# A change to a kernel

A Trainium2 kernel in raw Bass. Each change is traced through the code before it is run; then its result is given, and at the end why.

## The inputs

From the reference program:

~~~python
kernel_name = 'mk_audio_tower_d1_tok_audfeat1024_r4_80f5b6'
~~~

The reference program's inputs, by name, type and shape:

~~~text
x: float32 [32, 256, 256]
L0_tok_h0: float32 [8]
L0_attn_W: float32 [768, 256]
L0_attn_b: float32 [768]
L0_ffn_w1: float32 [1024, 256]
L0_ffn_conv_w: float32 [1024, 1, 3]
L0_ffn_conv_b: float32 [1024]
L0_ffn_w2: float32 [256, 1024]
~~~

## The kernel

This version passes the check below. Parts that the changes do not touch are left out, as marked.

~~~python
from contextlib import ExitStack
import concourse.bass as bass
from concourse import mybir
F32 = mybir.dt.float32
BF16 = mybir.dt.bfloat16
ALU = mybir.AluOpType
ACT = mybir.ActivationFunctionType
AX_X = mybir.AxisListType.X
P = 128
B, N, C = 32, 256, 256
L1, T = 131, 69
TAPS = 8
NH, HS = 16, 16
F = 1024
CK, FK = C // P, F // P
GB = 4
NG = B // GB
W = GB * T
HB = 4
VW = 32
PARTS = ((0, 0), (0, 1), (0, 2), (1, 0), (1, 1), (2, 0))
KS = len(PARTS) * HS
KM = KS + 3
MAGIC = 12582912.0
EPS = 1e-5
XR = 2 * GB
RES = 4
def build(nc, x, h0, attn_wT, bqk, bv, w1T, w2T, conv_w, conv_b, taps_at, ident, mask_q, mask_k, out):
    with ExitStack() as ctx:
        def sb(name, shape, dt=F32):
            return ctx.enter_context(nc.sbuf_tensor(name, shape, dt))
        def sem(name):
            return ctx.enter_context(nc.semaphore(name))
# ... lines 34 to 36 left out
        TT = sb("TT", [P, 2, T])
# ... lines 38 to 49 left out
        idm = sb("idm", [P, T], BF16)
        mq = sb("mq", [P, HB * T], BF16)
        mk = sb("mk", [P, HB * T], BF16)
        ones = sb("ones", [P, P])
        wsum = sb("wsum", [P, 2])
        wmean = sb("wmean", [P, 2])
        wscale = sb("wscale", [P, 2])
        half = sb("half", [T, GB])
        xin = sb("xin", [P, XR, 2, C])
        y = sb("y", [T, 2, GB, C])
        y_st = sb("y_st", [T, GB, 6])
        y_mv = sb("y_mv", [T, GB, 2])
        y_ve = sb("y_ve", [T, GB])
        y_rs = sb("y_rs", [T, GB])
        xn = sb("xn", [T, GB, C])
        xT = sb("xT", [P, CK, W])
        qkf = sb("qkf", [P, 4, W])
        qkr = sb("qkr", [P, 4, W])
        part = [sb(f"part{i}", [P, 4, W], BF16) for i in range(3)]
        q6 = sb("q6", [KM, 2, NH, W], BF16)
        k6 = sb("k6", [KM, 2, NH, W], BF16)
        v = sb("v", [T, 2, GB, NH, VW])
        mx = sb("mx", [T, NH, GB])
        mxr = sb("mxr", [T, NH, GB])
        mp = sb("mp", [T, 3, NH * GB], BF16)
        mT = sb("mT", [NH * GB, 3, T], BF16)
        pT = sb("pT", [T, 2, NH, T])
        oT = sb("oT", [P, NH // 4, T])
        rinv = sb("rinv", [T, NH])
        att = sb("att", [T, GB, C])
        h1 = sb("h1", [T, 2, GB, C])
        h_st = sb("h_st", [T, GB, 6])
        h_mv = sb("h_mv", [T, GB, 2])
        h_ve = sb("h_ve", [T, GB])
        h_rs = sb("h_rs", [T, GB])
        x2 = sb("x2", [T, GB, C])
        am = sb("am", [T, GB])
        amc = sb("amc", [T, GB])
        asc = sb("asc", [T, GB])
# ... lines 89 to 109 left out
        pair = [ctx.enter_context(nc.psum_tensor(f"pair{i}", [P, 2, 512], F32)) for i in range(4)]
        bank = [pair[i // 2][:, i % 2] for i in range(8)]
        parts_dram = nc.dram_tensor("parts_dram", (2, 3, 4, P, W), BF16, kind="Internal").ap()
        max_dram = nc.dram_tensor("max_dram", (2, 3, NH * GB, T), BF16, kind="Internal").ap()
# ... lines 114 to 119 left out
        c_zero = sem("c_zero")
# ... lines 121 to 126 left out
        c_bq = sem("c_bq")
# ... lines 128 to 144 left out
        qk_f = sem("qk_f")
# ... lines 146 to 152 left out
        v_done = sem("v_done")
        s_pe = sem("s_pe")
        s_max = sem("s_max")
# ... lines 156 to 160 left out
        st_pe = sem("st_pe")
# ... lines 162 to 197 left out
        res_done = sem("res_done")
        out_saved = sem("out_saved")
        x_in = [sem(f"x_in{i}") for i in range(XR)]
        def wait(eng, name, value):
            if not isinstance(value, int) or value > 0:
                eng.wait_ge(name, value)
        def steps(eng, step):
            for s in range(3):
                step(s, s % 2)
            with eng.Fori(0, (NG - 4) // 2) as r:
                step(2 * r + 3, 1, True)
                step(2 * r + 4, 0, True)
            for s in range(NG - 1, NG + 2):
                step(s, s % 2)
        def has(s, mid):
            return (True, True, True) if mid else (s < NG, 1 <= s <= NG, s >= 2)
        block = ctx.enter_context(nc.Block())
        @block.sync
        def _(sp):
            def load_x(g, par):
                for j in range(GB):
                    k = GB * par + j
                    sp.dma_start(xin[:, k], x[GB * g + j].rearrange("(p c) d -> p c d", c=2)).then_inc(x_in[k], 16)
            sp.dma_start(h0_b[:], h0[None, :].broadcast_to((P, TAPS))).then_inc(c_small, 16)
            sp.dma_start(at_sb[:], taps_at).then_inc(c_small, 16)
            load_x(0, 0)
            sp.dma_start(idf[:], ident).then_inc(c_ident, 16)
            sp.dma_start(wT[:], attn_wT.rearrange("(c p) n -> p c n", p=P)).then_inc(c_attn, 16)
            sp.dma_start(bqk_sb[:], bqk).then_inc(c_attn, 16)
            sp.dma_start(bv_b[:], bv[None, :].broadcast_to((T, C))).then_inc(c_attn, 16)
            sp.dma_start(stage_m[:, 0], mask_q).then_inc(c_attn, 16)
            sp.dma_start(stage_m[:, 1], mask_k).then_inc(c_attn, 16)
            load_x(1, 1)
            sp.dma_start(w1_raw[:], w1T.rearrange("(c p) n -> p c n", p=P)).then_inc(c_w1, 16)
            sp.dma_start(cw[:], conv_w).then_inc(c_w1, 16)
            sp.dma_start(cb[:], conv_b).then_inc(c_w1, 16)
            sp.dma_start(w2_raw[:], w2T.rearrange("(c p) n -> p c n", p=P)).then_inc(c_w2, 16)
            def step(s, par, mid=False):
                front, attend, ffn = has(s, mid)
                if (mid or 1 <= s < NG - 1):
                    wait(sp, y_pe, GB * s)
                    load_x(s + 1, 1 - par)
                if attend:
                    wait(sp, mT_done, s)
                    sp.dma_start(max_dram[1 - par].rearrange("i h t -> h i t"), mT[:]).then_inc(m_saved, 16)
                    wait(sp, m_saved, 16 * s)
                    sp.dma_start(q6[KS:KM, 1 - par].rearrange("i h w -> i (h w)"),
                                 max_dram[1 - par].rearrange("i h t -> i (h t)")).then_inc(m_rows, 16)
                if front:
                    for n, ready in enumerate((part_1, part_2, part_3)):
                        wait(sp, ready, s + 1)
                        sp.dma_start(parts_dram[par, n].rearrange("m p w -> p m w"), part[n][:]).then_inc(parts_saved, 16)
                        wait(sp, parts_saved, 48 * s + 16 * (n + 1))
                        for r6, ab in enumerate(PARTS):
                            for i, dst in enumerate((q6, k6)):
                                if ab[i] == n:
                                    src = parts_dram[par, n, 2 * i:2 * i + 2].rearrange("m (h d) w -> d (m h) w", d=HS)
                                    sp.dma_start(dst[HS * r6:HS * (r6 + 1), par], src).then_inc(q_stacked, 16)
                if ffn:
                    wait(sp, res_done, GB * (s - 1))
                    sp.dma_start(out[bass.ds(GB * (s - 2), GB)].rearrange("b t c -> t b c") if mid else
                                 out[GB * (s - 2):GB * (s - 1)].rearrange("b t c -> t b c"),
                                 res[:]).then_inc(out_saved, 16)
            steps(sp, step)
            wait(sp, out_saved, 16 * NG)
        @block.tensor
        def _(pe):
            wait(pe, c_filt, TAPS)
            for c in range(2):
                pe.matmul(bank[2 + c][:, 0:T], filt[:, c:N:2], filt[:, N:N + T], start=True, stop=False)
                pe.matmul(bank[2 + c][:, 0:T], filt[0:L1 - P, N + T + c:2 * N + T:2],
                          filt[0:L1 - P, 2 * N + T:2 * N + 2 * T], start=False, stop=True).then_inc(c_TT_pe, 1)
            wait(pe, c_TT, 2)
            wait(pe, c_ident, 16)
            wait(pe, c_idb, 2)
            wait(pe, c_ones, 1)
            def tokens(g, par, j):
                pe.wait_ge(x_in[GB * par + j], 8 * (g - par) + 16)
                if j == 0:
                    wait(pe, v_done, GB * g)
                    wait(pe, o_att, GB * (g - 1))
                if j == 1:
                    wait(pe, qk_f, 4 * g)
                    wait(pe, oT_done, GB * (g - 1))
                if j >= 2:
                    wait(pe, y_kept, GB * g + j - 1)
                for c in range(2):
                    mm = pe.matmul(bank[j % 2][0:T, 0:C], TT[:, c], xin[:, GB * par + j, c], start=c == 0, stop=c == 1)
                mm.then_inc(y_pe, 1)
            def turn_xn(g, h):
                wait(pe, xn_done, GB * g + 2 * h + 2)
                wait(pe, y_kept, GB * (g + 1))
                for jj in range(2):
                    for c in range(CK):
                        at = (jj * CK + c) * T
                        mm = pe.transpose(bank[h][:, at:at + T], xn[:, 2 * h + jj, c * P:(c + 1) * P], idf[0:T, 0:T])
                mm.then_inc(xT_pe, 1)
            def scores_t(g, par, j):
                for u in range(2):
                    wait(pe, p_done, 8 * g + 2 * j + u - 1)
                    if j == 0 and u == 0:
                        wait(pe, s_max, 8 * (g + 1))
                        wait(pe, mT_done, g + 1)
                        wait(pe, m_rows, 16 * (g + 1))
                    score_unit(g, par, j, u, k6, q6, KM, mk, st_pe)
            def score_unit(g, par, j, u, left, right, rows, mask, done):
                for hb in range(2):
                    bk = pair[1 + u][:, hb]
                    pe.matmul(bk[0:T, 0:HB * T], idm[:], mask[:], start=True, stop=False, skip_group_check=True)
                    for i in range(HB):
                        h = 8 * u + HB * hb + i
                        mm = pe.matmul(bk[0:T, i * T:(i + 1) * T], left[0:rows, par, h, j * T:(j + 1) * T],
                                       right[0:rows, par, h, j * T:(j + 1) * T], start=False, stop=i == HB - 1,
                                       skip_group_check=True)
                mm.then_inc(done, 1)
            def values(g, par, j, qk_so_far):
                wait(pe, p_done, 8 * g + 2 * j + 2)
                wait(pe, oT_done, GB * g + j)
                wait(pe, qk_f, qk_so_far)
                for h in range(NH):
                    q = h % 4
                    mm = pe.matmul(bank[1][VW * q:VW * (q + 1), (h // 4) * T:(h // 4 + 1) * T], v[:, par, j, h],
                                   pT[:, j % 2, h], start=True, stop=True, tile_position=(0, VW * q))
                mm.then_inc(oT_pe, 1)
            def turn_o(g, j, v_so_far):
                wait(pe, oT_done, GB * g + j + 1)
                wait(pe, o_att, GB * g + j)
                wait(pe, v_done, v_so_far)
                for i in range(NH // 4):
                    mm = pe.transpose(bank[0][0:T, i * P:(i + 1) * P], oT[:, i], idf[:])
                mm.then_inc(o_pe, 1)
            def turn_xq(g):
                wait(pe, xq_done, g + 1)
                wait(pe, res_done, GB * g)
                bk = bank[6].bitcast(BF16)
                for j in range(GB):
                    for c in range(CK):
                        at = (j * CK + c) * (T + 1)
                        mm = pe.transpose(bk[:, at:at + T], xq[:, j, c * P:(c + 1) * P], idb[0:T, 0:T])
                mm.then_inc(xqT_pe, 1)
            def spread_rb(g):
                wait(pe, dg_done, g + 1)
                pe.matmul(bank[7][:, 0:W], ones[0:T, :], dg[:].rearrange("p b t -> p (b t)"),
                          start=True, stop=True).then_inc(rb_pe, 1)
            def project(g, m):
                if m == 0:
                    wait(pe, xT_done, 2 * g + 2)
                if m > 0:
                    wait(pe, qk_f, 4 * g + m)
                for c in range(CK):
                    mm = pe.matmul(bank[1][:, 0:W], wT[:, c, m * P:(m + 1) * P], xT[:, c], start=c == 0, stop=c == 1)
                mm.then_inc(qk_pe, 1)
                if m > 0:
                    wait(pe, v_done, GB * g + m)
                for c in range(CK):
                    mm = pe.matmul(bank[0][0:T, 0:C], xT[:, c, m * T:(m + 1) * T], wT[:, c, 2 * C:3 * C],
                                   start=c == 0, stop=c == 1)
                mm.then_inc(v_pe, 1)
            def scores(g, par, j, u):
                wait(pe, s_max, 8 * g + 2 * j + u - 1)
                if j == 0 and u == 0:
                    wait(pe, q_stacked, 16 * 2 * len(PARTS) * (g + 1))
                    wait(pe, p_done, 8 * g)
                score_unit(g, par, j, u, q6, k6, KS, mq, s_pe)
            def turn_m(g):
                wait(pe, m_parts, 4 * (g + 1))
                wait(pe, s_max, 8 * (g + 1))
                pe.sem_inc(passed, 1)
                bk = bank[4].bitcast(BF16)
                for i in range(3):
                    mm = pe.transpose(bk[0:NH * GB, i * (T + 1):i * (T + 1) + T], mp[:, i], idb[0:T, 0:T])
                mm.then_inc(mT_pe, 1)
            def hidden(g, m):
                if m == 0:
                    wait(pe, xqT_done, g + 1)
                if m == 1:
                    wait(pe, rb_done, g + 1)
                if m >= 2:
                    wait(pe, hid_done, FK * g + m - 1)
                for c in range(CK):
                    mm = pe.matmul(bank[6 + m % 2][:, 0:W], w1q[:, c, m * P:(m + 1) * P], xqT[:, c], start=c == 0, stop=c == 1)
                mm.then_inc(f1_pe, 1)
            def turn_amx(g):
                wait(pe, amx_done, g + 1)
                wait(pe, hid_done, FK * (g + 1))
                for j in range(GB):
                    mm = pe.transpose(bank[6][0:T, j * P:(j + 1) * P], amx[:, j * T:(j + 1) * T], idf[:])
                mm.then_inc(amxT_pe, 1)
            def spread_s2(g):
                wait(pe, f_scale, 5 * (g + 1))
                pe.matmul(bank[7][:, 0:W], ones[0:T, :], dg2[:].rearrange("p b t -> p (b t)"),
                          start=True, stop=True).then_inc(s2_pe, 1)
            def down(g, j):
                if j == 0 or j == 2:
                    wait(pe, hq_done, 2 * g + j // 2 + 1)
                if j == 1:
                    wait(pe, hq_done, 2 * g + 2)
                if j >= 2:
                    wait(pe, res_done, GB * g + j - 1)
                for m in range(FK):
                    mm = pe.matmul(bank[6 + j % 2][0:T, 0:C], hq[:, m, j * T:(j + 1) * T], w2q[:, m], start=m == 0, stop=m == FK - 1)
                mm.then_inc(f2_pe, 1)
            def step(s, par, mid=False):
                front, attend, ffn = has(s, mid)
                a, d, e = s, s - 1, s - 2
                if front:
                    for j in range(GB):
                        tokens(a, par, j)
                for m in range(FK):
                    if attend:
                        scores(d, 1 - par, m // 2, m % 2)
                    if front and m == FK - 3:
                        turn_xn(a, 0)
                        turn_xn(a, 1)
                if not mid and s == 0:
                    wait(pe, c_attn, 80)
                if ffn:
                    turn_xq(e)
                    spread_rb(e)
                if not mid and s == 2:
                    wait(pe, c_w1q, 3)
                if ffn:
                    hidden(e, 0)
                for m in range(1, FK + 1):
                    if ffn and m < FK:
                        hidden(e, m)
                    if front and m % 3 == 1 and m < 4 * 3:
                        project(a, m // 3)
                    if attend and m == 2:
                        turn_m(d)
                if not mid and s == 1:
                    wait(pe, c_wabs, 2)
                    pe.matmul(bank[6][:, 0:2], ones[:], wsum[:], start=True, stop=True).then_inc(c_wsum, 1)
                if not mid and s == 2:
                    wait(pe, c_w2q, 3)
                if attend:
                    scores_t(d, 1 - par, 0)
                if front:
                    project(a, 3)
                if ffn:
                    turn_amx(e)
                for j in range(1, GB + 2):
                    if attend and j < GB:
                        scores_t(d, 1 - par, j)
                    if attend and 1 <= j <= GB:
                        values(d, 1 - par, j - 1, 4 * (a + 1) if front else 4 * NG)
                    if ffn and j == 1:
                        spread_s2(e)
                    if attend and j >= 2:
                        turn_o(d, j - 2, GB * (a + 1) if front else GB * NG)
                    if ffn and j >= 4:
                        down(e, j - 4)
                for j in range(2, GB):
# ... lines 451 to 454 left out
        def _(act):
            wait(act, c_TT_pe, 2)
            for c in range(2):
                act.copy(TT[:, c], bank[2 + c][:, 0:T]).then_inc(c_TT, 1)
            def keep_y(a, ap_, j):
                wait(act, y_pe, GB * a + j + 1)
                if j == 0:
                    wait(act, h1_done, GB * (a - 1))
                act.copy(y[:, ap_, j], bank[j % 2][0:T, 0:C]).then_inc(y_kept, 1)
            def keep_xT(a, h):
                wait(act, xT_pe, 2 * a + h + 1)
                if h == 0:
                    wait(act, v_pe, GB * a)
                src = bank[h][:, 0:2 * CK * T].rearrange("p (b c t) -> p c b t", c=CK, t=T)
                dst = xT[:, :, 2 * h * T:2 * (h + 1) * T].rearrange("p c (b t) -> p c b t", t=T)
                act.copy(dst, src).then_inc(xT_done, 1)
            def keep_xq(e):
                wait(act, xqT_pe, e + 1)
                wait(act, f1_pe, FK * e)
                src = bank[6].bitcast(BF16)[:, 0:GB * CK * (T + 1)].rearrange("p (b c t) -> p c b t", c=CK, t=T + 1)[:, :, :, 0:T]
                for c in range(CK):
                    ins = act.copy(xqT[:, c].rearrange("p (b t) -> p b t", t=T), src[:, c])
                ins.then_inc(xqT_done, 1)
                wait(act, rb_pe, e + 1)
                wait(act, hid_done, FK * e)
                act.copy(rb[:], bank[7][:, 0:W]).then_inc(rb_done, 1)
            def conv(e, m):
                wait(act, hid_done, FK * e + m + 1)
                if m == 0:
                    wait(act, hq_done, 2 * e)
                    wait(act, cv_right, FK * e)
                if m >= RES:
                    wait(act, cv_right, FK * e + m - RES + 1)
                k = m % RES
                h_in = hid[:, k].rearrange("p b t -> p (b t)")
                act.activation(sl[:, m], h_in, ACT.Identity, bias=cb[:, m:m + 1],
                               scale=cw[:, m, 1:2]).then_inc(cv_mid, 1)
                act.activation(rt[:, k].rearrange("p b t -> p (b t)"), h_in, ACT.Copy, scale=cw[:, m, 2:3]).then_inc(rt_done, 1)
            def silu_table(e):
                wait(act, table, e)
                act.activation(unused[:], idf[0:1, 0:1], ACT.Silu).then_inc(table, 1)
            def silu(e, half_):
                wait(act, cv_right, FK * e + FK // 2 * (half_ + 1))
                cs = slice(FK // 2 * half_, FK // 2 * (half_ + 1))
                act.activation(sl[:, cs], sl[:, cs], ACT.Silu).then_inc(sl_done, 1)
            def keep_m(d):
                wait(act, mT_pe, d + 1)
                wait(act, m_saved, 16 * d)
                act.copy(mT[:], bank[4].bitcast(BF16)[0:NH * GB, 0:3 * (T + 1)].rearrange("p (i t) -> p i t", t=T + 1)[:, :, 0:T]).then_inc(mT_done, 1)
            def keep_qkv(a, ap_, m):
                wait(act, qk_pe, 4 * a + m + 1)
                if m == 0:
                    wait(act, part_3, a)
                    wait(act, rest_1, a)
                act.activation(qkf[:, m], bank[1][:, 0:W], ACT.Identity, bias=bqk_sc[:, m:m + 1],
                               scale=0.25 if m < 2 else 1.0).then_inc(qk_f, 1)
                wait(act, v_pe, GB * a + m + 1)
                if m == 0:
                    wait(act, oT_pe, GB * (a - 1))
                act.copy(v[:, ap_, m, :, 0:HS], bank[0][0:T, 0:C].rearrange("p (h d) -> p h d", d=HS)).then_inc(v_done, 1)
            def exponentials(d, j):
                for u in range(2):
                    wait(act, st_pe, 8 * d + 2 * j + u + 1)
                    if u == 0:
                        wait(act, oT_pe, GB * d + j - 1)
                    act.activation(pT[:, j % 2, 8 * u:8 * u + 2 * HB].rearrange("p (k h) t -> p k (h t)", k=2),
                                   pair[1 + u][0:T, :, 0:HB * T], ACT.Exp).then_inc(p_done, 1)
            def keep_o(d, j):
                wait(act, oT_pe, GB * d + j + 1)
                wait(act, o_pe, GB * d + j)
                act.copy(oT[:].rearrange("p a t -> p (a t)"), bank[1][:, 0:W]).then_inc(oT_done, 1)
            def sum_weights():
                scratch = sl[:].rearrange("p a t -> p (a t)")[:, 0:CK * F]
                wait(act, c_w1, 48)
                act.activation(scratch, w1_raw[:].rearrange("p c n -> p (c n)"), ACT.Abs, accum_out=wsum[:, 0:1]).then_inc(c_wabs, 1)
                wait(act, c_w2, 16)
                wait(act, c_wabs, 1)
                act.activation(scratch, w2_raw[:].rearrange("p c n -> p (c n)"), ACT.Abs, accum_out=wsum[:, 1:2]).then_inc(c_wabs, 1)
            def step(s, par, mid=False):
                front, attend, ffn = has(s, mid)
                a, d, e = s, s - 1, s - 2
                if front:
                    for j in range(GB):
                        keep_y(a, par, j)
                    keep_xT(a, 0)
                    keep_xT(a, 1)
                if ffn:
                    keep_xq(e)
                if not mid and s == 0:
                    wait(act, c_bq, 1)
                    wait(act, c_zero, 4)
                for m in range(FK):
                    if ffn:
                        conv(e, m)
                    if front and m % 3 == 1:
                        keep_qkv(a, par, m // 3)
                    if attend and m == 2:
                        keep_m(d)
                if ffn:
                    silu_table(e)
                if front:
                    keep_qkv(a, par, 3)
                if ffn:
                    silu(e, 0)
                    silu(e, 1)
                if not mid and s == 0:
                    sum_weights()
                if attend:
                    for j in range(GB + 1):
                        if j < GB:
                            exponentials(d, j)
                        if j >= 1:
                            keep_o(d, j - 1)
            steps(act, step)
        @block.vector
        def _(dve):
            wait(dve, c_small, 32)
            for t in range(TAPS):
                if t:
                    wait(dve, c_filt, t)
                dst = hit if t else filt[:]
                ins = dve.tensor_scalar(dst, at_sb[:], float(t), h0_b[:, t:t + 1], ALU.is_equal, ALU.mult)
                if t:
                    ins.then_inc(c_hit, 1)
                    wait(dve, c_hit, t)
                    dve.tensor_tensor(filt[:], filt[:], hit, ALU.add).then_inc(c_filt, 1)
                else:
                    ins.then_inc(c_filt, 1)
            wait(dve, c_ident, 16)
# ... lines 584 to 587 left out
            dve.tensor_copy(mq[:], stage_m[:, 0]).then_inc(c_mask, 1)
            dve.tensor_copy(mk[:], stage_m[:, 1]).then_inc(c_mask, 1)
            dve.tensor_scalar(bqk_sc[:, 0:2], bqk_sb[:, 0:2], 0.25, None, ALU.mult)
            dve.tensor_copy(bqk_sc[:, 2:4], bqk_sb[:, 2:4]).then_inc(c_bq, 1)
            def front_stats(g, par, j):
                wait(dve, y_kept, GB * g + j + 1)
                wait(dve, y_mean, GB * (g - 1) + j + 1)
                dve.bn_stats(y_st[:, j], y[:, par, j]).then_inc(y_stat, 1)
            def front_means(g, h):
                wait(dve, y_stat, GB * g + 2 * h + 2)
                wait(dve, xn_done, GB * g)
                dve.sem_inc(passed, 1)
                for j in range(2 * h, 2 * h + 2):
                    dve.bn_aggr(y_mv[:, j], y_st[:, j]).then_inc(y_mean, 1)
            def front_norm(g, par, h):
                wait(dve, y_rstd, 2 * g + h + 1)
                if h == 0:
                    wait(dve, xT_pe, 2 * g)
                for j in range(2 * h, 2 * h + 2):
                    dve.tensor_scalar(xn[:, j], y[:, par, j], y_mv[:, j, 0:1], y_rs[:, j:j + 1],
                                      ALU.subtract, ALU.mult).then_inc(xn_done, 1)
            def attend_out(g, par, j):
                wait(dve, o_pe, GB * g + j + 1)
                o = bank[0][0:T, :].rearrange("p (h w) -> p h w", w=VW)
                wait(dve, o_att, GB * g + j)
                dve.reciprocal(rinv[:], o[:, :, HS]).then_inc(o_rinv, 1)
                wait(dve, o_rinv, GB * g + j + 1)
                wait(dve, h1_done, GB * (g - 1) + j + 1)
                dve.tensor_tensor(att[:, j].rearrange("p (h d) -> p h d", d=HS), o[:, :, 0:HS],
                                  rinv[:].unsqueeze(2).broadcast_to((T, NH, HS)), ALU.mult).then_inc(o_att, 1)
            def attend_stats(g, par, j):
                wait(dve, h1_done, GB * g + j + 1)
                wait(dve, h_mean, GB * (g - 1) + j + 1)
                dve.bn_stats(h_st[:, j], h1[:, par, j]).then_inc(h_stat, 1)
            def attend_means(g):
                wait(dve, h_stat, GB * (g + 1))
                wait(dve, x2_done, GB * g)
                dve.sem_inc(passed, 1)
                for j in range(GB):
                    dve.bn_aggr(h_mv[:, j], h_st[:, j]).then_inc(h_mean, 1)
            def attend_norm(g, par):
                wait(dve, h_rstd, g + 1)
                wait(dve, xs_done, GB * g)
                for j in range(GB):
                    dve.tensor_scalar(x2[:, j], h1[:, par, j], h_mv[:, j, 0:1], h_rs[:, j:j + 1],
                                      ALU.subtract, ALU.mult).then_inc(x2_done, 1)
            def largest(g):
                wait(dve, x2_done, GB * (g + 1))
                wait(dve, a_scale, 4 * g)
                dve.tensor_reduce(am[:], x2[:], AX_X, ALU.max, apply_absolute_value=True).then_inc(x2_max, 1)
            def scales(g):
                wait(dve, x2_max, g + 1)
                dve.tensor_scalar(amc[:], am[:], EPS, None, ALU.max).then_inc(a_scale, 1)
                wait(dve, a_scale, 4 * g + 1)
                dve.reciprocal(ars[:], amc[:]).then_inc(a_scale, 1)
                dve.tensor_scalar(arw[:], amc[:], 1.0 / 127.0, wmean[0:T, 0:1], ALU.mult, ALU.mult).then_inc(a_scale, 1)
                wait(dve, a_scale, 4 * g + 2)
                wait(dve, xs_done, GB * g)
                dve.tensor_scalar(asc[:], ars[:], 127.0, None, ALU.mult).then_inc(a_scale, 1)
                wait(dve, a_scale, 4 * g + 3)
                wait(dve, rb_pe, g)
                dve.tensor_tensor(dg[:], idf[0:T, 0:T].unsqueeze(1).broadcast_to((T, GB, T)),
                                  arw[:].unsqueeze(2).broadcast_to((T, GB, T)), ALU.mult).then_inc(dg_done, 1)
            def attend_round(g):
                wait(dve, xs_done, GB * (g + 1))
                wait(dve, xqT_pe, g)
                dve.tensor_scalar(xq[:], xs[:], MAGIC, None, ALU.subtract).then_inc(xq_done, 1)
            def split_1(g):
                wait(dve, qk_f, 4 * (g + 1))
                wait(dve, parts_saved, 48 * g)
                dve.tensor_copy(part[0][:], qkf[:]).then_inc(part_1, 1)
            def split_2(g):
                wait(dve, rest_1, g + 1)
                wait(dve, parts_saved, 48 * g)
                dve.tensor_copy(part[1][:], qkr[:]).then_inc(part_2, 1)
            def maxima(g, j, u):
                wait(dve, s_pe, 8 * g + 2 * j + u + 1)
                if j == 0 and u == 0:
                    wait(dve, m_parts, 4 * g)
                dve.tensor_reduce(mx[:, 8 * u:8 * u + 2 * HB, j].rearrange("p (k h) -> p k h", k=2),
                                  pair[1 + u][0:T, :, 0:HB * T].rearrange("p k (h t) -> p k h t", t=T),
                                  AX_X, ALU.max).then_inc(s_max, 1)
            def max_parts(g):
                m = mx[:].rearrange("p h b -> p (h b)")
                r = mxr[:].rearrange("p h b -> p (h b)")
                wait(dve, s_max, 8 * (g + 1))
                wait(dve, mT_pe, g)
                dve.tensor_scalar(mp[:, 0], m, -1.0, None, ALU.mult).then_inc(m_parts, 1)
                wait(dve, m_parts, 4 * g + 1)
                dve.scalar_tensor_tensor(out=r, in0=m, scalar=-1.0, in1=mp[:, 0], op0=ALU.mult, op1=ALU.subtract).then_inc(m_parts, 1)
                wait(dve, m_parts, 4 * g + 2)
                dve.tensor_copy(mp[:, 1], r).then_inc(m_parts, 1)
                wait(dve, m_parts, 4 * g + 3)
                dve.tensor_tensor(mp[:, 2], r, mp[:, 1], ALU.subtract).then_inc(m_parts, 1)
            def dequant(g, m):
                k = m % RES
                wait(dve, f1_pe, FK * g + m + 1)
                if m == 0:
                    wait(dve, rb_done, g + 1)
                    wait(dve, cv_right, FK * g)
                if m >= RES:
                    wait(dve, cv_right, FK * g + m - RES + 1)
                dve.tensor_tensor(hid[:, k].rearrange("p b t -> p (b t)"), bank[6 + m % 2][:, 0:W], rb[:], ALU.mult).then_inc(hid_done, 1)
            def left_tap(g, m):
                k = m % RES
                wait(dve, cv_mid, FK * g + m + 1)
                c = sl[:, m].rearrange("p (b t) -> p b t", t=T)
                dve.scalar_tensor_tensor(out=c[:, :, 1:T], in0=hid[:, k, :, 0:T - 1], scalar=cw[:, m, 0:1],
                                         in1=c[:, :, 1:T], op0=ALU.mult, op1=ALU.add).then_inc(cv_left, 1)
            def chunk_max(g):
                wait(dve, sl_done, 2 * (g + 1))
                wait(dve, amxT_pe, g)
                dve.tensor_reduce(amx[:], sl[:].rearrange("p m t -> p t m"), AX_X, ALU.max, apply_absolute_value=True).then_inc(amx_done, 1)
            def ffn_scale(g):
                wait(dve, amxT_pe, g + 1)
                wait(dve, f_scale, 5 * g)
                dve.tensor_reduce(a2[:], bank[6][0:T, 0:GB * P].rearrange("p (b n) -> p b n", n=P), AX_X, ALU.max).then_inc(f_scale, 1)
                wait(dve, f_scale, 5 * g + 1)
                dve.tensor_scalar(a2c[:], a2[:], EPS, None, ALU.max).then_inc(f_scale, 1)
                wait(dve, f_scale, 5 * g + 2)
                dve.reciprocal(a2r[:], a2c[:]).then_inc(f_scale, 1)
                wait(dve, res_done, GB * g)
                dve.tensor_scalar(a2w[:], a2c[:], 1.0 / 127.0, wmean[0:T, 1:2], ALU.mult, ALU.mult).then_inc(f_scale, 1)
                wait(dve, f_scale, 5 * g + 3)
                wait(dve, s2_pe, g)
                dve.scalar_tensor_tensor(out=dg2[:], in0=idf[0:T, 0:T].unsqueeze(1).broadcast_to((T, GB, T)), scalar=127.0,
                                         in1=a2r[:].unsqueeze(2).broadcast_to((T, GB, T)), op0=ALU.mult,
                                         op1=ALU.mult).then_inc(f_scale, 1)
            def ffn_round(g, h):
                two = slice(2 * h * T, 2 * (h + 1) * T)
                if h == 0:
                    wait(dve, s2_pe, g + 1)
                    wait(dve, amx_done, g + 1)
                    wait(dve, f2_pe, GB * g)
                dve.tensor_tensor(sl[:, :, two], sl[:, :, two], bank[7][:, two].unsqueeze(1).broadcast_to((P, FK, 2 * T)),
                                  ALU.mult).then_inc(u_done, 1)
                wait(dve, u_done, 2 * g + h + 1)
                dve.tensor_scalar(hq[:, :, two], sl[:, :, two], MAGIC, MAGIC, ALU.add, ALU.subtract).then_inc(hq_done, 1)
            def result(g, par, j):
                wait(dve, f2_pe, GB * g + j + 1)
                if j == 0:
                    wait(dve, f_scale, 5 * (g + 1))
                    wait(dve, out_saved, 16 * g)
                dve.scalar_tensor_tensor(out=res[:, j], in0=bank[6 + j % 2][0:T, 0:C], scalar=a2w[:, j:j + 1],
                                         in1=h1[:, par, j], op0=ALU.mult, op1=ALU.add).then_inc(res_done, 1)
            def quant_weights():
                wait(dve, c_wsum, 1)
                dve.tensor_scalar(wmean[:], bank[6][:, 0:2], 1.0 / (C * F), EPS, ALU.mult, ALU.max).then_inc(c_wmean, 1)
                wait(dve, c_wmean, 1)
                dve.reciprocal(wscale[:], wmean[:]).then_inc(c_wmean, 1)
                wait(dve, c_wmean, 2)
                for i, (raw, q, done) in enumerate(((w1_raw, w1q, c_w1q), (w2_raw, w2q, c_w2q))):
                    dve.tensor_scalar(raw[:], raw[:], wscale[:, i:i + 1], MAGIC, ALU.mult, ALU.add).then_inc(done, 1)
                    wait(dve, done, 1)
                    dve.tensor_scalar(raw[:], raw[:], MAGIC, 1.0, ALU.subtract, ALU.min).then_inc(done, 1)
                    wait(dve, done, 2)
                    dve.tensor_scalar(q[:], raw[:], -1.0, None, ALU.max).then_inc(done, 1)
            def step(s, par, mid=False):
                front, attend, ffn = has(s, mid)
                a, d, e = s, s - 1, s - 2
                if front:
                    front_stats(a, par, 0)
                    front_stats(a, par, 1)
                if ffn:
                    attend_norm(e, par)
                if attend:
                    maxima(d, 0, 0)
                if ffn:
                    largest(e)
                if front:
                    front_means(a, 0)
                if attend:
                    maxima(d, 0, 1)
                if front:
                    front_stats(a, par, 2)
                    front_stats(a, par, 3)
                    front_means(a, 1)
                if ffn:
                    scales(e)
                if attend:
                    maxima(d, 1, 0)
                if front:
                    front_norm(a, par, 0)
                if attend:
                    maxima(d, 1, 1)
                if front:
                    front_norm(a, par, 1)
                for n in range(4, FK):
                    if attend:
                        maxima(d, n // 2, n % 2)
                    if ffn and n == 4:
                        attend_round(e)
                for m in range(FK + 1):
                    if ffn and m < FK:
                        dequant(e, m)
                    if attend and m == 0:
                        max_parts(d)
                    if ffn and m >= 1:
                        left_tap(e, m - 1)
                if ffn:
                    chunk_max(e)
                if front:
                    split_1(a)
                if ffn:
                    ffn_scale(e)
                if front:
                    split_2(a)
                if attend:
                    attend_out(d, 1 - par, 0)
                if ffn:
                    ffn_round(e, 0)
                if attend:
                    attend_out(d, 1 - par, 1)
                    attend_stats(d, 1 - par, 0)
                if ffn:
                    ffn_round(e, 1)
                if not mid and s == 1:
                    quant_weights()
                for j in range(2, GB):
                    if attend:
                        attend_out(d, 1 - par, j)
                        attend_stats(d, 1 - par, j - 1)
                    if ffn:
                        result(e, par, j - 2)
                if attend:
                    attend_stats(d, 1 - par, GB - 1)
                    attend_means(d)
                for j in range(2, GB):
                    if ffn:
                        result(e, par, j)
            steps(dve, step)
        @block.gpsimd
        def _(pool):
            pool.memset(ones[:], 1.0).then_inc(c_ones, 1)
            pool.memset(half[:], -0.5)
            pool.memset(v[:], 0.0).then_inc(c_zero, 1)
            wait(pool, c_zero, 1)
            pool.memset(v[:, 0, :, :, HS:HS + 1], 1.0).then_inc(c_zero, 1)
            pool.memset(v[:, 1, :, :, HS:HS + 1], 1.0).then_inc(c_zero, 1)
            wait(pool, c_zero, 3)
            pool.memset(k6[KS:KM], 1.0).then_inc(c_zero, 1)
            wait(pool, c_zero, 4)
            def front_rstd(g, h):
                wait(pool, y_mean, GB * g + 2 * h + 2)
                pool.sem_inc(passed, 1)
                two = slice(2 * h, 2 * h + 2)
                pool.tensor_scalar(y_ve[:, two], y_mv[:, two, 1], EPS, None, ALU.add).then_inc(y_var, 1)
                wait(pool, y_var, 2 * g + h + 1)
                pool.tensor_tensor(y_rs[:, two], y_ve[:, two], half[:, two], ALU.pow).then_inc(y_rstd, 1)
            def add_bias(g, par):
                if isinstance(g, int) and g == 0:
                    wait(pool, c_attn, 80)
                wait(pool, xn_done, GB * (g + 1))
                pool.tensor_tensor(y[:, par], y[:, par], bv_b[:].unsqueeze(1).broadcast_to((T, GB, C)), ALU.add).then_inc(y_bias, 1)
            def residual(g, par, j):
                wait(pool, o_att, GB * g + j + 1)
                if j == 0:
                    wait(pool, y_bias, g + 1)
                    wait(pool, res_done, GB * (g - 1))
                pool.tensor_tensor(h1[:, par, j], att[:, j], y[:, par, j], ALU.add).then_inc(h1_done, 1)
            def attend_rstd(g):
                wait(pool, h_mean, GB * (g + 1))
                pool.sem_inc(passed, 1)
                pool.tensor_scalar(h_ve[:], h_mv[:, :, 1], EPS, None, ALU.add).then_inc(h_var, 1)
                wait(pool, h_var, g + 1)
                pool.tensor_tensor(h_rs[:], h_ve[:], half[:], ALU.pow).then_inc(h_rstd, 1)
            def attend_scale(g):
                wait(pool, a_scale, 4 * g + 4)
                wait(pool, xq_done, g)
                pool.sem_inc(passed, 1)
                for j in range(GB):
                    pool.tensor_scalar(xs[:, j], x2[:, j], asc[:, j:j + 1], MAGIC, ALU.mult, ALU.add).then_inc(xs_done, 1)
            def split_rest_1(g):
                wait(pool, part_1, g + 1)
                wait(pool, part_2, g)
                wait(pool, part_3, g)
                pool.tensor_tensor(qkr[:], qkf[:], part[0][:], ALU.subtract).then_inc(rest_1, 1)
            def split_3(g):
                wait(pool, part_2, g + 1)
                wait(pool, parts_saved, 48 * g)
                pool.tensor_tensor(part[2][:], qkr[:], part[1][:], ALU.subtract).then_inc(part_3, 1)
            def right_tap(g, m):
                k = m % RES
                wait(pool, rt_done, FK * g + m + 1)
                wait(pool, cv_left, FK * g + m + 1)
                c = sl[:, m].rearrange("p (b t) -> p b t", t=T)
                pool.tensor_tensor(c[:, :, 0:T - 1], c[:, :, 0:T - 1], rt[:, k, :, 1:T], ALU.add).then_inc(cv_right, 1)
            def step(s, par, mid=False):
                front, attend, ffn = has(s, mid)
                a, d, e = s, s - 1, s - 2
                if front:
                    front_rstd(a, 0)
                    front_rstd(a, 1)
                if ffn:
                    attend_scale(e)
                if front:
                    add_bias(a, par)
                if ffn:
                    for m in range(FK):
                        right_tap(e, m)
                if front:
                    split_rest_1(a)
                    split_3(a)
                if attend:
                    for j in range(GB):
                        residual(d, 1 - par, j)
                    attend_rstd(d)
            steps(pool, step)
_INS = ["x", "h0", "attn_wT", "bqk", "bv", "w1T", "w2T", "conv_w", "conv_b", "taps_at", "ident", "mask_q", "mask_k"]
def shape_constants():
    import numpy as np
    at = np.full((P, 2 * (N + T)), -1.0, np.float32)
    i, n, o = np.arange(L1), np.arange(N), np.arange(T)
    level1 = n[None, :] + 6 - 2 * i[:, None]
    level2 = i[:, None] + 6 - 2 * o[None, :]
    both = np.concatenate([level1, level2], 1)
# ... lines 904 to 906 left out
    far = np.float32(-1e30)
    mask = np.zeros((2, P, HB, T), np.float32)
    mask[0, :T] = np.where(k > q, far, np.float32(0))[:, None, :]
    mask[1, :T] = np.where(q > k, far, np.float32(0))[:, None, :]
    mask = mask.reshape(2, P, HB * T)
    return at, np.eye(P, dtype=np.float32), mask[0], mask[1]
def kernel(x, L0_tok_h0, L0_attn_W, L0_attn_b, L0_ffn_w1, L0_ffn_conv_w, L0_ffn_conv_b, L0_ffn_w2):
# ... lines 914 to 916 left out
    at, ident, mask_q, mask_k = shape_constants()
# ... lines 918 to 932 left out
    args = [nc.dram_tensor(n, a.shape, mybir.dt.from_np(a.dtype), kind="ExternalInput").ap() for n, a in arrays.items()]
    out = nc.dram_tensor("out", (B, T, C), F32, kind="ExternalOutput").ap()
# ... lines 935 to 938 left out
~~~

## The check

Each version is built for the chip and then run in the instruction-level simulator with its race detector on. The run must end, and the outputs must be finite and agree with the reference within bounds. A version can fail by a data race, a semaphore race, a deadlock, NaN or inf, wrong values, a read of memory that it has not written, or a refusal by the build. The simulator fills memory that was never written with NaN and refuses most reads of bytes that still belong to an earlier tile. The race detector takes semaphore waits and drains, with what follows from them, as order. Queue order serves between TensorE's matmuls and transposes, except in the row-tile case below; on another engine it does not order a compute instruction's write after an earlier compute instruction's read, whatever the distance. It also counts as data races, when nothing orders them, two engines on one PSUM bank and 32-partition quadrant, reads included; two matmuls from different row tiles of one tiling mode into one bank and quadrant; and two Pool instructions in which different Q7 cores both read or both write the same 16 partitions, the cores being counted from each operand's start partition. A wait on an engine's compute instruction covers its earlier compute instructions. Most reads of SBUF or PSUM bytes last written under another tensor's name are refused, padding included.

## Change 1, to the kernel above

~~~diff
--- before.py
+++ after.py
@@ -66,14 +66,14 @@
         qkf = sb("qkf", [P, 4, W])
         qkr = sb("qkr", [P, 4, W])
         part = [sb(f"part{i}", [P, 4, W], BF16) for i in range(3)]
-        q6 = sb("q6", [KM, 2, NH, W], BF16)
-        k6 = sb("k6", [KM, 2, NH, W], BF16)
-        v = sb("v", [T, 2, GB, NH, VW])
+        q6 = sb("q6", [P, 2, NH, W], BF16)
+        k6 = sb("k6", [P, 2, NH, W], BF16)
+        v = sb("v", [P, 2, GB, NH, VW])
         mx = sb("mx", [T, NH, GB])
         mxr = sb("mxr", [T, NH, GB])
         mp = sb("mp", [T, 3, NH * GB], BF16)
         mT = sb("mT", [NH * GB, 3, T], BF16)
-        pT = sb("pT", [T, 2, NH, T])
+        pT = sb("pT", [P, 2, NH, T])
         oT = sb("oT", [P, NH // 4, T])
         rinv = sb("rinv", [T, NH])
         att = sb("att", [T, GB, C])
@@ -238,6 +238,8 @@
                     wait(sp, y_pe, GB * s)
                     load_x(s + 1, 1 - par)
                 if attend:
+                    if not mid and s == 1:
+                        wait(sp, c_zero, 7)
                     wait(sp, mT_done, s)
                     sp.dma_start(max_dram[1 - par].rearrange("i h t -> h i t"), mT[:]).then_inc(m_saved, 16)
                     wait(sp, m_saved, 16 * s)
@@ -271,6 +273,10 @@
             wait(pe, c_ident, 16)
             wait(pe, c_idb, 2)
             wait(pe, c_ones, 1)
+            W1, W2, W3 = 10, 8, 8
+            def keep_clock(bk, n):
+                for _ in range(n):
+                    pe.matmul(bk[:, 0:P], ones[:], ones[:], start=True, stop=True, skip_group_check=True)
             def tokens(g, par, j):
                 pe.wait_ge(x_in[GB * par + j], 8 * (g - par) + 16)
                 if j == 0:
@@ -299,7 +305,7 @@
                         wait(pe, s_max, 8 * (g + 1))
                         wait(pe, mT_done, g + 1)
                         wait(pe, m_rows, 16 * (g + 1))
-                    score_unit(g, par, j, u, k6, q6, KM, mk, st_pe)
+                    score_unit(g, par, j, u, k6, q6, P, mk, st_pe)
             def score_unit(g, par, j, u, left, right, rows, mask, done):
                 for hb in range(2):
                     bk = pair[1 + u][:, hb]
@@ -403,27 +409,35 @@
                 if front:
                     for j in range(GB):
                         tokens(a, par, j)
-                for m in range(FK):
-                    if attend:
-                        scores(d, 1 - par, m // 2, m % 2)
-                    if front and m == FK - 3:
-                        turn_xn(a, 0)
-                        turn_xn(a, 1)
+                if attend:
+                    for n in range(3):
+                        scores(d, 1 - par, n // 2, n % 2)
                 if not mid and s == 0:
                     wait(pe, c_attn, 80)
+                if ffn:
+                    wait(pe, res_done, GB * e)
+                    keep_clock(bank[7], W1)
+                if front:
+                    turn_xn(a, 0)
+                    turn_xn(a, 1)
+                for n in range(3, 5):
+                    if attend:
+                        scores(d, 1 - par, n // 2, n % 2)
+                    if front:
+                        project(a, n - 3)
                 if ffn:
                     turn_xq(e)
                     spread_rb(e)
                 if not mid and s == 2:
                     wait(pe, c_w1q, 3)
-                if ffn:
-                    hidden(e, 0)
-                for m in range(1, FK + 1):
-                    if ffn and m < FK:
+                for m in range(FK):
+                    if ffn:
                         hidden(e, m)
-                    if front and m % 3 == 1 and m < 4 * 3:
-                        project(a, m // 3)
-                    if attend and m == 2:
+                    if attend and m < 3:
+                        scores(d, 1 - par, (m + 5) // 2, (m + 5) % 2)
+                    if front and m < 2:
+                        project(a, m + 2)
+                    if attend and m == 4:
                         turn_m(d)
                 if not mid and s == 1:
                     wait(pe, c_wabs, 2)
@@ -431,9 +445,11 @@
                 if not mid and s == 2:
                     wait(pe, c_w2q, 3)
                 if attend:
+                    wait(pe, s_max, 8 * (d + 1))
+                    keep_clock(bank[2], W2)
                     scores_t(d, 1 - par, 0)
-                if front:
-                    project(a, 3)
+                    wait(pe, qk_f, 4 * (a + 1) if front else 4 * NG)
+                    keep_clock(bank[1], W3)
                 if ffn:
                     turn_amx(e)
                 for j in range(1, GB + 2):
@@ -511,13 +527,13 @@
                 wait(act, v_pe, GB * a + m + 1)
                 if m == 0:
                     wait(act, oT_pe, GB * (a - 1))
-                act.copy(v[:, ap_, m, :, 0:HS], bank[0][0:T, 0:C].rearrange("p (h d) -> p h d", d=HS)).then_inc(v_done, 1)
+                act.copy(v[0:T, ap_, m, :, 0:HS], bank[0][0:T, 0:C].rearrange("p (h d) -> p h d", d=HS)).then_inc(v_done, 1)
             def exponentials(d, j):
                 for u in range(2):
                     wait(act, st_pe, 8 * d + 2 * j + u + 1)
                     if u == 0:
                         wait(act, oT_pe, GB * d + j - 1)
-                    act.activation(pT[:, j % 2, 8 * u:8 * u + 2 * HB].rearrange("p (k h) t -> p k (h t)", k=2),
+                    act.activation(pT[0:T, j % 2, 8 * u:8 * u + 2 * HB].rearrange("p (k h) t -> p k (h t)", k=2),
                                    pair[1 + u][0:T, :, 0:HB * T], ACT.Exp).then_inc(p_done, 1)
             def keep_o(d, j):
                 wait(act, oT_pe, GB * d + j + 1)
@@ -536,26 +552,28 @@
                 if front:
                     for j in range(GB):
                         keep_y(a, par, j)
+                    if not mid and s == 0:
+                        wait(act, c_bq, 1)
+                        wait(act, c_zero, 3)
+                if ffn:
+                    silu_table(e)
+                if front:
                     keep_xT(a, 0)
                     keep_xT(a, 1)
+                    keep_qkv(a, par, 0)
+                    keep_qkv(a, par, 1)
                 if ffn:
                     keep_xq(e)
-                if not mid and s == 0:
-                    wait(act, c_bq, 1)
-                    wait(act, c_zero, 4)
                 for m in range(FK):
                     if ffn:
                         conv(e, m)
-                    if front and m % 3 == 1:
-                        keep_qkv(a, par, m // 3)
-                    if attend and m == 2:
+                    if front and m < 2:
+                        keep_qkv(a, par, m + 2)
+                    if attend and m == 4:
                         keep_m(d)
-                if ffn:
-                    silu_table(e)
-                if front:
-                    keep_qkv(a, par, 3)
-                if ffn:
-                    silu(e, 0)
+                    if ffn and m == FK // 2 + 1:
+                        silu(e, 0)
+                if ffn:
                     silu(e, 1)
                 if not mid and s == 0:
                     sum_weights()
@@ -750,45 +768,42 @@
                     front_stats(a, par, 1)
                 if ffn:
                     attend_norm(e, par)
+                if front:
+                    front_means(a, 0)
                 if attend:
                     maxima(d, 0, 0)
-                if ffn:
-                    largest(e)
-                if front:
-                    front_means(a, 0)
-                if attend:
-                    maxima(d, 0, 1)
                 if front:
                     front_stats(a, par, 2)
                     front_stats(a, par, 3)
                     front_means(a, 1)
                 if ffn:
+                    largest(e)
+                if attend:
+                    maxima(d, 0, 1)
+                if front:
+                    front_norm(a, par, 0)
+                if ffn:
                     scales(e)
-                if attend:
-                    maxima(d, 1, 0)
-                if front:
-                    front_norm(a, par, 0)
-                if attend:
-                    maxima(d, 1, 1)
                 if front:
                     front_norm(a, par, 1)
-                for n in range(4, FK):
+                for n in range(2, 5):
                     if attend:
                         maxima(d, n // 2, n % 2)
-                    if ffn and n == 4:
+                    if ffn and n == 3:
                         attend_round(e)
                 for m in range(FK + 1):
                     if ffn and m < FK:
                         dequant(e, m)
-                    if attend and m == 0:
+                    if attend and m < 3:
+                        maxima(d, (m + 5) // 2, (m + 5) % 2)
+                    if attend and m == 3:
                         max_parts(d)
+                    if front and m == 5:
+                        split_1(a)
                     if ffn and m >= 1:
                         left_tap(e, m - 1)
                 if ffn:
                     chunk_max(e)
-                if front:
-                    split_1(a)
-                if ffn:
                     ffn_scale(e)
                 if front:
                     split_2(a)
@@ -822,11 +837,15 @@
             pool.memset(half[:], -0.5)
             pool.memset(v[:], 0.0).then_inc(c_zero, 1)
             wait(pool, c_zero, 1)
-            pool.memset(v[:, 0, :, :, HS:HS + 1], 1.0).then_inc(c_zero, 1)
-            pool.memset(v[:, 1, :, :, HS:HS + 1], 1.0).then_inc(c_zero, 1)
-            wait(pool, c_zero, 3)
+            pool.memset(v[0:T, 0, :, :, HS:HS + 1], 1.0).then_inc(c_zero, 1)
+            pool.memset(v[0:T, 1, :, :, HS:HS + 1], 1.0).then_inc(c_zero, 1)
+            pool.memset(pT[:].rearrange("p k h t -> p (k h t)"), 0.0).then_inc(c_zero, 1)
+            wait(pool, c_zero, 4)
+            pool.memset(k6[KS:P].bitcast(F32), 0.0).then_inc(c_zero, 1)
+            wait(pool, c_zero, 5)
             pool.memset(k6[KS:KM], 1.0).then_inc(c_zero, 1)
-            wait(pool, c_zero, 4)
+            wait(pool, c_zero, 6)
+            pool.memset(q6[KS:P].bitcast(F32), 0.0).then_inc(c_zero, 1)
             def front_rstd(g, h):
                 wait(pool, y_mean, GB * g + 2 * h + 2)
                 pool.sem_inc(passed, 1)
@@ -887,6 +906,7 @@
                         right_tap(e, m)
                 if front:
                     split_rest_1(a)
+                if front:
                     split_3(a)
                 if attend:
                     for j in range(GB):
~~~

### Trace

1. The diff, in order.
- `q6`, `k6`, `v` and `pT` grow to P partitions.
- SP gains `wait(sp, c_zero, 7)` at s == 1.
- PE gains `keep_clock` on banks 7, 2 and 1, with waits on `res_done`, `s_max` and `qk_f`.
- `scores_t` contracts over P rows.
- PE's scores, turn_xn, project and turn_m are reordered.
- ACT writes `v[0:T]` and `pT[0:T]`. Its c_zero wait drops from 4 to 3. silu_table, keep_qkv, keep_m and silu(e,0) move.
- DVE moves maxima, front_means, largest, attend_round, max_parts and split_1.
- Pool gains memsets of pT, k6[96:128] and q6[96:128]. `if front` is split with no effect.

2. Space: an SBUF tensor with fewer partitions already reserves its bytes on all 128, as the Trainium skill's size model of bytes per partition implies, so per-partition bytes do not change.

3. The c_zero count: v is 1, the ones columns are 2 and 3, pT is 4, k6 zero is 5, k6 ones is 6 and q6 zero is 7. Pool waits 1, 4, 5 and 6 before the dependent memsets. ACT waits 3, which covers every v memset. All increments come from Pool in queue order, so no foreign increment can meet a wait.

4. Could k6 and q6 memsets conflict between Q7 cores? k6[96:128] runs on cores 0 and 1, counted from its start, while the pT memset wrote 96..127 on cores 6 and 7; `wait(pool, c_zero, 4)` separates them. k6 zero and k6 ones are separated by 5. The q6 memset has no wait 7 behind it on Pool. The next instruction is front_rstd's add on partitions 0..68, which does not meet 96..127. Then `wait(pool, y_var, 1)` covers the q6 memset too, before `qkr[:]` writes 96..127 on cores 6 and 7.

5. Are the padded operand rows written before they are read? q6 rows 96..98 come by DMA after SP's c_zero 7; rows 99..127 stay 0. k6 rows 96..98 are 1, the rest 0. The F32 bitcast of W = 276 bf16 gives 138 words, an even split under the same name. Both parities are covered. PE reads 128 rows in scores_t only after m_rows 16, which follows SP's wait 7, so k6, q6 and pT memsets are all before it. The masks' product is unchanged, the extra terms being 0*0.

6. pT: ACT waited only c_zero 3, yet the pT memset is the fourth. Does Exp race with it? exponentials(0,0) waits st_pe 1; PE issued that after m_rows 16, which follows SP's c_zero 7. Ordered. `values` contracts rows 69..127 as zero times zero, since v[:] is memset over 128 rows. Its tiles stay in row position 0 with four column positions.

7. keep_clock(bank[7]). Last readers are DVE `result` of e-1 at j=3, earlier ffn_round, and ACT's rb copy. `wait(pe, res_done, GB * e)` covers the DVE ones; the rb copy was awaited by rb_done in hidden(e-1,1). At s=2 the value is 0, but nothing has used bank 7; quant_weights reads bank 6, and turn_xq waits xq_done 1, later on DVE. spread_rb then overwrites with start=True.

8. keep_clock(bank[2]): s_max 8(d+1) means all maxima have read pairs 1 and 2; previous Exp reads were closed by p_done 8g in scores. keep_m reads bank 4, another bank. scores_t opens with start=True.

9. keep_clock(bank[1]): with front, qk_f 4(a+1) closes ACT's project reads. At s=NG, qk_f 4*NG is old, so does keep_o(NG-2,3) still read bank 1? turn_o(NG-2,3) in the previous PE step waited oT_done GB*(NG-2)+4, which is that read. DVE's attend_out reads bank 0. The ones operand is fp32, 128 columns, 512 bytes of the bank, legal.

10. Deadlock, middle step. PE: tokens, scores 0-2, turn_xn, scores 3, project 0, scores 4, project 1, turn_xq, spread_rb, then hidden m with scores 5-7 and project 2-3, turn_m after hidden 4. DVE: maxima 0 between the means, 1, norm 0, scales, norm 1, maxima 2, 3, attend_round, 4, then dequant m with maxima 5-7.
- scores 2 needs maxima 0, whose preceding stats need only tokens 0 and 1.
- turn_xn(1) needs norm 1, behind maxima 1 and scales; scores 1 is issued and rb_pe g is old.
- turn_xq needs attend_round behind maxima 3; scores 3 is issued.
- hidden 0 needs keep_xq, behind keep_qkv 0 and 1; projects 0 and 1 are issued.
- dequant 0 follows maxima 4; scores 4 is issued. project 3 needs keep_qkv 2, behind conv 0, which needs dequant 0; hidden 0 is issued.
- scores 7 needs maxima 5, issued work. turn_m needs max_parts at DVE m=3 after dequant 3 and left_tap 1; hidden 3 and conv 1 are issued.
No cycle so far.

11. ACT tail: conv 4 needs dequant 4, needing hidden 4, which precedes turn_m; keep_m then needs turn_m. silu(e,0) after conv 5 needs cv_right 8e+4, so left_tap 3, at DVE m=4, before dequant 5. split_1 at m=5 needs keep_qkv 3, at ACT m=1. scores_t needs mT_done and m_rows, both without later PE work. The new PE res_done wait depends only on step s-1.

12. Edges. s=0: project 0..3 all run, m=0,1 in both loops; the ACT waits on c_bq and c_zero 3 depend on DVE and Pool set-up only. s=1: no ffn, but maxima 5-7, max_parts and split_1 still sit in the FK+1 loop. s=NG and NG+1: the front or attend parts vanish on every engine alike.

13. Overwrites after moves: silu(e,0) touches sl[:,0:4], whose right taps are done, while conv 6-7 and the taps use sl[:,4:8]. keep_xT keeps v_pe GB*a; keep_qkv keeps part_3 and rest_1 on qkf and oT_pe on v. SP's DMA into q6/k6[par] follows mT_done s, hence PE's earlier scores_t. keep_xT's reads of banks 0 and 1 precede project 0 through xT_done 2g+2. Set-up lines for c_idb are left out; they are not changed by the diff.

14. Weighing: no fault was found. The riskiest new access is the pT zeroing against Exp with ACT waiting only c_zero 3; SP's `wait(sp, c_zero, 7)` closes it through m_rows and st_pe. The next riskiest, the dummy matmuls in bank 1 at s=NG, is closed by turn_o's oT_done. The forecast is a pass.

Verdict before the run: it passes the check (chance of passing: 85 in 100).

### Result

The version passed the check.

## Why change 1 passed

A near version failed with a data race:

~~~text
RaceCondition: Serialization hazard (Pool instruction with Q7 core 6 writing SBUF partitions 96-111 then Pool instruction with Q7 core 0 writing SBUF partitions 96-111): the earlier instruction is Pool instruction #8 and engine Pool is only synchronized with Pool instructions through #4 when the current instruction issues; two Q7 cores both reading, or both writing, the same 16 SBUF partitions at the same time can corrupt data and hang the Pool engine (seen on trn2 hardware). Make the Pool engine wait for the earlier instruction's completion before it issues the current one.
Earlier instruction:
[cut]
~~~

From that version to this one (the hunks that bear on the fault; 8 others are left out):

~~~diff
--- before.py
+++ after.py
@@ -830,12 +837,14 @@
             pool.memset(half[:], -0.5)
             pool.memset(v[:], 0.0).then_inc(c_zero, 1)
-            pool.memset(pT[:], 0.0).then_inc(c_zero, 1)
-            pool.memset(q6[KS:P], 0.0).then_inc(c_zero, 1)
-            pool.memset(k6[KS:P], 0.0).then_inc(c_zero, 1)
-            wait(pool, c_zero, 4)
+            wait(pool, c_zero, 1)
             pool.memset(v[0:T, 0, :, :, HS:HS + 1], 1.0).then_inc(c_zero, 1)
             pool.memset(v[0:T, 1, :, :, HS:HS + 1], 1.0).then_inc(c_zero, 1)
+            pool.memset(pT[:].rearrange("p k h t -> p (k h t)"), 0.0).then_inc(c_zero, 1)
+            wait(pool, c_zero, 4)
+            pool.memset(k6[KS:P].bitcast(F32), 0.0).then_inc(c_zero, 1)
+            wait(pool, c_zero, 5)
             pool.memset(k6[KS:KM], 1.0).then_inc(c_zero, 1)
-            wait(pool, c_zero, 7)
+            wait(pool, c_zero, 6)
+            pool.memset(q6[KS:P].bitcast(F32), 0.0).then_inc(c_zero, 1)
             def front_rstd(g, h):
                 wait(pool, y_mean, GB * g + 2 * h + 2)
~~~

The easiest place to break is Pool's set-up. `pool.memset(pT[:]...)` starts at partition 0, so core 6 writes partitions 96-111. `k6[KS:P]` starts at 96, so core 0 writes those same partitions. The tensors differ, but the message's rule concerns cores sharing 16 partitions. `wait(pool, c_zero, 4)` stands between the two memsets. Waits for 5 and 6 then order `k6[KS:KM]` and `q6[KS:P]`. The first later full-height Pool write is `qkr[:]`; `wait(pool, y_var, 2 * g + h + 1)`, with value 1 at first, already covers the q6 memset.

In the near version `v[:]`, `pT[:]`, `q6[KS:P]` and `k6[KS:P]` followed one another, and the wait for 4 came only after them. Its message has core 6, then core 0, both writing 96-111, with no Pool wait between. Likely the pair is pT's memset and q6's; the cut message does not name it, and `v[:]` has the same core layout.

The data are also sound. Rows 99 to 127 of q6 and k6 are zero. SP's `wait(sp, c_zero, 7)` precedes the DMA into q6 rows 96 to 98. Through `m_rows` and `st_pe` it also orders the pT memset before the first Exp, although ACT waits only for 3.

The trace in hindsight. The forecast was right. Step 4 decided it: it counted cores from each start partition, found cores 6 and 7 against 0 and 1, and named `wait(pool, c_zero, 4)`; the near version's message confirms that hazard. Step 14 nevertheless ranked the pT zeroing against Exp as the riskiest access, ahead of this one.

`scores` unit 7 does need maxima 5, and `max_parts` does follow left_tap 1. Step 2 rests its space argument on an inference from the size model. The omitted tail of PE's step bears on the claims about `res_done` and was not flagged.

The pass settles, for the simulator, the reordered queues, the dummy matmuls and the padded contractions. A chip run is not run.

To carry over. When set-up memsets on Pool begin at different start partitions, map each one's Q7 cores onto physical partitions and look for a Pool wait between any two that put different cores on the same 16, even if the tensors differ.
